# A change to a kernel

A Trainium2 kernel in raw Bass for eight cores. Each change is traced through the code before it is run; then its result is given, and at the end why.

## The inputs

From the reference program:

~~~python
kernel_name = 'mk_adj_ffn_d1_adj_r2_0e735d'
~~~

The reference program's inputs, by name, type and shape, before any split over the cores:

~~~text
x: float32 [32, 256, 128]
adj: float32 [256, 256]
L0_gnn_Wg0: float32 [128, 128]
L0_gnn_bg0: float32 [128]
L0_gnn_Wg1: float32 [128, 128]
L0_gnn_bg1: float32 [128]
L0_gnn_Wih: float32 [4, 512, 128]
L0_gnn_Whh: float32 [4, 512, 128]
L0_gnn_bih: float32 [4, 512]
L0_gnn_bhh: float32 [4, 512]
L0_ffn_router_w: float32 [32, 128]
L0_ffn_router_b: float32 [32]
L0_ffn_W1: float32 [32, 128, 32]
L0_ffn_b1: float32 [32, 32]
L0_ffn_W2: float32 [32, 32, 128]
L0_ffn_b2: float32 [32, 128]
~~~

## The kernel

This version passes the check below. Parts that the changes do not touch are left out, as marked.

~~~python
from contextlib import ExitStack
import numpy as np
import concourse.bass as bass
from concourse import mybir
F32 = mybir.dt.float32
F32R = mybir.dt.float32r
BF16 = mybir.dt.bfloat16
ALU = mybir.AluOpType
ACT = mybir.ActivationFunctionType
AX = mybir.AxisListType
NCORES = 8
P = 128
GB = 4
T = 256
KT = T // P
TOK = GB * T
PAIR = 2
HALF = PAIR * T
EPS = 1e-5
QUAD = 32
RANK1 = 3 * QUAD
UNPICKED = -1e30
I_, F_, G_, O_ = 0, 1, 2, 3
# ... lines 24 to 28 left out
BUFFER = [0, 3, 2, 1, 0, 2, 0]
WIDEST = T // 3 * GB
HI_ON_SCALAR = []
def batches(k):
    if k < PAIR0:
        return slice(k, k + 1)
    return slice(0, GB) if k == REST else slice(PAIR * (k - PAIR0), PAIR * (k - PAIR0) + PAIR)
def width(k, i):
    return (T // STREAMS[k][i][0]) * (batches(k).stop - batches(k).start)
# ... lines 38 to 47 left out
def gates_until(k, i, q):
    return sum(len(gates_of(k, s)) for _, s in STREAMS[k][:i]) + gates_of(k, STREAMS[k][i][1]).index(q) + 1
def products_until(k, i, q):
    s = STREAMS[k][i][1]
    mates = [m for m in gates_of(k, s) if gate_place(k, m)[0] == gate_place(k, q)[0]]
    return sum(len(gates_of(k, s)) for _, s in STREAMS[k][:i]) + max(products_of(k, s).index(m) for m in mates) + 1
# ... lines 54 to 63 left out
BTILES = 2
# ... lines 65 to 67 left out
def final_after(t):
    return max(p for p in range(1, MP + 1) if t % p == p - 1 and t < T // p * p)
def token_order():
    order = [(b, 6 * a + 4 * c) for b in range(GB) for a in range(32) for c in range(2)]
    for b in range(GB):
        order += [(b, 6 * a + 4 * c) for a in range(32, 42) for c in range(2)] + [(b, 252)]
    for u in range(GB // PAIR):
        bs = range(PAIR * u, PAIR * u + PAIR)
        order += [(b, 12 * a + 1 + 8 * c) for a in range(21) for c in range(2) for b in bs] + [(b, 253) for b in bs]
    for p in (3, 4):
        order += [(b, t) for t in range(T) if final_after(t) == p for b in range(GB)]
    assert len(set(order)) == TOK == NBLOCK * BLOCK
    assert all(final_after(t) == 1 for _, t in order[:BLOCK]) and all(final_after(t) <= 2 for _, t in order[:2 * BLOCK])
# ... lines 81 to 104 stand in the diff
    EPT = P // HE
    TILES = TOK // P
    assert EQ == 8 and HE == 32 and E == 32
    ctx = ExitStack()
    with ctx:
        def sb(name, shape, dt=F32):
            return ctx.enter_context(nc.sbuf_tensor(name, shape, dt))
        def sem(name):
            return ctx.enter_context(nc.semaphore(name))
        def sems(name, n):
            return [sem(f"{name}{i}") for i in range(n)]
        def hi_lo(name, shape):
# ... lines 117 to 123 stand in the diff
        zeros = sb("zeros", [P, HALF], BF16)
        rank = sb("rank", [P, E])
        warm = sb("warm", [P, 1])
# ... lines 127 to 143 stand in the diff
        b1_sel = sb("b1_sel", [4 * E, E, HE], BF16)
        st1 = sb("st1", [P, TILES, 6])
# ... lines 146 to 152 stand in the diff
        hp_hi, hp_lo = hi_lo("hp", [P, GB, 2, T // 2])
        hs_hi, hs_lo = hi_lo("hs", [P, 2, WIDEST])
        gact = sb("gact", [P, 4, 4, WIDEST])
        lw_raw = gact[:, :, :, :].rearrange("p u q n -> p (u q n)")[:, 0:len(LSTM_WEIGHTS) * 4 * P].rearrange("p (j g) -> p j g", g=4 * P)
        cell, tc = sb("cell", [P, 4, WIDEST]), sb("tc", [P, 4, WIDEST])
        ig, fc, hf = (sb(name, [P, 2, WIDEST]) for name in ("ig", "fc", "hf"))
        h_of_p1 = sb("h_of_p1", [P, GB, T])
        h_of_p2 = sb("h_of_p2", [P, 2, HALF // 2])
        h_of_p3 = sb("h_of_p3", [P, T // 3 * GB])
        h_of_p4 = sb("h_of_p4", [P, T // 4 * GB])
        x2T = sb("x2T", [P, TOK])
        st2 = sb("st2", [P, TILES, 6])
# ... lines 165 to 171 stand in the diff
        oh4 = sb("oh4", [P, BTILES, 4 * E], BF16)
        ohT = sb("ohT", [4 * E, TOK], BF16)
        NHM = 4
        hm_hi, hm_lo = ([sb(f"hm_{part}{n}", [P, HALF], F32R) for n in range(NHM)] for part in ("hi", "lo"))
# ... lines 176 to 195 stand in the diff
        h_hi_ready, hf_ready, h_lo_ready = sems("h_hi_ready", NSTREAM), sems("hf_ready", NSTREAM), sems("h_lo_ready", NSTREAM)
        x2T_ready = sems("x2T_ready", NBLOCK)
        x2_ready, ln2_stat, ln2_moments, ln2_var, ln2_rstd = (sem(n) for n in ("x2_ready", "ln2_stat", "ln2_moments", "ln2_var", "ln2_rstd"))
        xn2_ready, xn2T_ready, xn2T_hi_ready, xn2T_lo_ready = (sem(n) for n in ("xn2_ready", "xn2T_ready", "xn2T_hi_ready", "xn2T_lo_ready"))
        logits_ready, pick_step, oh_ready, ohT_ps_ready, ohT_ready = (sem(n) for n in ("logits_ready", "pick_step", "oh_ready", "ohT_ps_ready", "ohT_ready"))
        mid_ready, hm_hi_ready, hm_lo_ready, hm_used = sem("mid_ready"), sem("hm_hi_ready"), sem("hm_lo_ready"), sem("hm_used")
# ... lines 202 to 208 stand in the diff
            p = STREAMS[k][i][0]
            return hb[:, s:s + p * (T // p - 1) + 1:p, batches(k)]
        def as_tokens(flat, k):
            if k < PAIR0:
                return flat.rearrange("p (w r) -> p r w", r=2)
            if k < REST:
                return flat.rearrange("p (b w) -> p w b", b=PAIR)
            return flat.rearrange("p (t b) -> p t b", b=GB)
        def is_last(k, i):
# ... lines 218 to 232 left out
        def gate_ps(k, i, q):
            n, at = gate_place(k, q)
            return bank[n][:, at:at + width(k, i)]
        def cols(k):
            return slice(k * BLOCK, k * BLOCK + BLOCK)
        def tiles(k):
            return range(k * BTILES, k * BTILES + BTILES)
        def mid_bank(k, j):
            return bank[j] if k == NBLOCK - 1 else mid_ps[j % 2]
        W1_AT, W2_AT, R_AT = 0, E * HE, 2 * E * HE
        RB_AT = HE + P
        PIECE = E * HE // 2
        block = ctx.enter_context(nc.Block())
        @block.sync
        def _(sp):
            x_v = x_nat_d.rearrange("s (j d) -> s j d", d=P)
            lw_v = lstm_w_d.rearrange("h (j g) -> h j g", g=4 * P)
            for u in range(GB):
# ... lines 251 to 260 stand in the diff
                sp.dma_start(lw_raw[:, j, :], lw_v[:, j, :]).then_inc(lw_loaded[p - 1], 16)
            sp.dma_start(xT[:, :], xT_d).then_inc(xT_loaded, 16)
            sp.dma_start(ew_raw[:, :], expert_w_d).then_inc(ew_loaded, 16)
            sp.dma_start(eb_raw[:, :], expert_b_d).then_inc(eb_loaded, 16)
            for k in range(NBLOCK):
                sp.wait_ge(out_ready, k + 1)
                sp.dma_start(out_d[:, cols(k)], out_sb[:, cols(k)]).then_inc(stored, 16)
            sp.wait_ge(stored, 16 * NBLOCK)
        @block.gpsimd
# ... lines 270 to 288 stand in the diff
                pool.wait_ge(moments, count)
                nc.gpsimd.tensor_tensor(ve[:, at], mv[:, at, 1], eps[:, at], ALU.add).then_inc(var_done, 1)
                pool.wait_ge(var_done, count)
                nc.gpsimd.tensor_tensor(rs[:, at], ve[:, at], half_neg[:, at], ALU.pow).then_inc(rstd, 1)
            def weight_lo(j):
                pool.wait_ge(lw_hi_made, j + 1)
                nc.gpsimd.tensor_tensor(lw_lo[:, j, :], lw_raw[:, j, :], lw_hi[:, j, :].bitcast(F32),
                                        ALU.subtract).then_inc(lw_lo_made[j], 1)
            def expert_lo(n):
                pool.wait_ge(ew_hi_made, n + 1)
                c = slice(n * PIECE, n * PIECE + PIECE)
# ... lines 300 to 302 left out
            def mask_experts():
                pool.wait_ge(const_made, 1)
                nc.gpsimd.affine_select(out=b1_sel[:, :, :], in_=zeros[:, 0:HE].unsqueeze(1).to_broadcast([4 * E, E, HE]),
                                        compare_op=ALU.is_equal, fill=UNPICKED, base=-3 * E,
                                        pattern=[[-1, E], [0, HE]], channel_multiplier=1).then_inc(mask_made, 1)
            def add_x(k, at, n, h, view=lambda v: v):
                nc.gpsimd.tensor_tensor(view(x2T[:, at:at + n]), h, view(xT[:, at:at + n]), ALU.add)\
                    .then_inc(x2T_ready[k], 1)
            def even_tokens(n):
                for b in range(GB):
# ... lines 313 to 326 left out
            def x2_final_p2(u):
                pool.wait_ge(hf_ready[PAIR0 + u], 2)
                h = h_of_p2[:, u, :]
                at = BLOCK + 21 * GB + 86 * u
# ... lines 331 to 334 left out
            def x2_final_p3():
# ... lines 336 to 339 left out
                add_x(2, at + 252, GB, h_of_p3[:, 336:340])
            def unit(name):
                kind, n = name[:2], name[2:]
                if name == "const":
                    constants()
                elif kind == "lp":
                    u = int(n)
                    power(ve1, ln1_var[u], rs1, mv1, ln1_moments[u], 1, slice(u * KT, u * KT + KT), ln1_rstd[u])
                elif kind == "lw":
                    weight_lo(int(n))
                elif name == "gbias":
                    pool.wait_ge(lb_loaded, 16)
                    nc.gpsimd.tensor_tensor(gbias[:, :], lb_raw[:, 0, :], lb_raw[:, 1, :], ALU.add).then_inc(gbias_made, 1)
                elif kind == "ew":
                    expert_lo(int(n))
                elif name == "mask":
# ... lines 356 to 364 left out
                elif kind == "e4":
                    x2_final_p3()
                else:
                    k = int(name[1])
                    power(ve2, ln2_var, rs2, mv2, ln2_moments, k + 1, slice(tiles(k).start, tiles(k).stop), ln2_rstd)
# ... lines 370 to 372 left out
        def _(pe):
# ... lines 374 to 377 left out
            def keep_warm():
                pe.wait_ge(const_made, 1)
                for _ in range(N_WARM):
                    nc.tensor.matmul(bank[6][:, :], zeros[:, 0:P], zeros[:, :], start=True, stop=True)
            def fill(n, at):
                for _ in range(n):
                    nc.tensor.matmul(bank[at][:, 0:T], zeros[:, 0:P], zeros[:, 0:T], start=True, stop=True)
            def adjacency(o, src):
# ... lines 386 to 417 stand in the diff
                mates = [m for m in range(4) if gate_place(k, m)[0] == gate_place(k, q)[0]]
                used = [gates_until(k, n, m) for n in range(i) for m in mates if m in gates_of(k, STREAMS[k][n][1])]
                if used:
                    pe.wait_ge(gate_done[k], max(used))
                elif k == PAIR1:
                    pe.wait_ge(gate_done[1], 3)
                elif k == REST:
                    for u in (PAIR0, PAIR1):
# ... lines 426 to 435 left out
            def gates_x(k, i):
                p, s = STREAMS[k][i]
                w = LSTM_WEIGHTS.index(f"ih{p}")
                pe.wait_ge(const_made, N_CONST)
# ... lines 440 to 444 left out
                if p == 1:
                    pe.wait_ge(gnn_hi[k], 3)
# ... lines 447 to 457 left out
                wc = lambda q: slice(q * P, q * P + P)
                gates = products_of(k, s)
                if not whole:
                    for q in gates:
                        gate_is_free(k, i, q)
                        first_of_bank = k == REST or gate_place(k, q)[1] == 0
                        three(out(q), lw_hi[:, w, wc(q)], lw_lo[:, w, wc(q)], r_hi, r_lo, first_of_bank, False)
                    return
                early = (I_,) if p == 1 else gates if k == REST else gates[:2]
                for q in early:
                    gate_is_free(k, i, q)
                    nc.tensor.matmul(out(q), lw_hi[:, w, wc(q)], r_hi, start=True, stop=False)
                    nc.tensor.matmul(out(q), lw_lo[:, w, wc(q)], r_hi, start=False, stop=False)
# ... lines 471 to 477 stand in the diff
                    else:
                        gate_is_free(k, i, q)
                        three(out(q), lw_hi[:, w, wc(q)], lw_lo[:, w, wc(q)], r_hi, r_lo, True, True).then_inc(gate_ready[k], 1)
            def gates_h(k, i):
                p, s = STREAMS[k][i]
                w, N, u = LSTM_WEIGHTS.index(f"hh{p}"), width(k, i), BUFFER[k]
                pe.wait_ge(lw_lo_made[w], 1)
                pe.wait_ge(h_hi_ready[k], i)
                for q in products_of(k, s):
                    c = slice(q * P, q * P + P)
# ... lines 488 to 490 left out
                for q in products_of(k, s):
                    c = slice(q * P, q * P + P)
                    nc.tensor.matmul(gate_ps(k, i, q), lw_hi[:, w, c], hs_lo[:, u // 2, 0:N],
                                     start=False, stop=(k == REST or q in (O_, G_))).then_inc(gate_ready[k], 1)
            def to_rows(src):
                for n in range(BTILES):
                    mm = nc.tensor.transpose(misc_ps[:, n * P:n * P + P], src(n), ident[:, :])
                return mm
# ... lines 499 to 503 left out
            def expert(kind, k, j=None):
# ... lines 505 to 513 left out
                elif kind == "x":
                    pe.wait_ge(xn2_ready, k + 1)
                    to_rows(lambda n: xn2[:, tiles(k)[n], :]).then_inc(xn2T_ready, 1)
                elif kind == "l":
                    pe.wait_ge(const_made, N_CONST)
# ... lines 519 to 522 left out
                    nc.tensor.matmul(o, ones16[:, :], eb_cat[:, RB_AT:RB_AT + 2 * E].unsqueeze(1).to_broadcast([3 * E, BTILES, 2 * E]),
                                     start=True, stop=False)
                    for n in range(BTILES):
                        t = slice(k * BLOCK + n * P, k * BLOCK + n * P + P)
                        nc.tensor.matmul(o[:, n, :], xn2T_hi[:, t], router[:, :, :].rearrange("p r e -> p (r e)"), start=False, stop=False)
                        mm = nc.tensor.matmul(o[:, n, 0:E], xn2T_lo[:, t], router[:, 0, :], start=False, stop=n == BTILES - 1)
                    mm.then_inc(logits_ready, 1)
                elif kind == "o":
                    pe.wait_ge(oh_ready, k + 1)
                    o16 = misc_ps[:, :].bitcast(BF16)
                    for n in range(BTILES):
                        mm = nc.tensor.transpose(o16[0:4 * E, n * P:n * P + P], oh4[:, n, :], ident16[:, :])
                    mm.then_inc(ohT_ps_ready, 1)
                elif kind == "w":
                    pe.wait_ge(const_made, N_CONST)
# ... lines 538 to 540 left out
                    for n in range(QP):
                        w = slice(W1_AT + (j * QP + n) * P, W1_AT + (j * QP + n) * P + P)
                        three(mid_bank(k, j)[:, n * BLOCK:n * BLOCK + BLOCK], ew_hi[:, w], ew_lo[:, w], xn2T_hi[:, cols(k)],
                              xn2T_lo[:, cols(k)], n == 0, False)
                elif kind == "b":
# ... lines 546 to 551 left out
                    for n in range(QP):
                        o = mid_bank(k, j)[:, n * BLOCK:n * BLOCK + BLOCK]
                        e = slice((j * QP + n) * EPT, (j * QP + n) * EPT + EPT)
                        w = slice(W1_AT + (j * QP + n) * P, W1_AT + (j * QP + n) * P + P)
                        mm = nc.tensor.matmul(o, b1_sel[:, e, :].rearrange("p e h -> p (e h)"), ohT[:, cols(k)],
                                              start=not ahead, stop=ahead and n == QP - 1)
                        if not ahead:
                            mm = three(o, ew_hi[:, w], ew_lo[:, w], xn2T_hi[:, cols(k)], xn2T_lo[:, cols(k)], False, True)
                    mm.then_inc(mid_ready, 1)
                else:
# ... lines 562 to 565 left out
                        pe.wait_ge(eb_cat_made, 3)
                        nc.tensor.matmul(o, eb_cat[:, HE:HE + P], ohT[0:3 * E, cols(k)], start=True, stop=False)
                    pe.wait_ge(hm_lo_ready, i + 1)
                    for n in range(QP):
                        q, c = j * QP + n, slice(n * BLOCK, n * BLOCK + BLOCK)
                        w = slice(W2_AT + q * P, W2_AT + q * P + P)
                        pe.wait_ge(ew_lo_made[w.start // PIECE], 1)
                        mm = three(o, ew_hi[:, w], ew_lo[:, w], hm_hi[i % NHM][:, c], hm_lo[i % NHM][:, c], False, q == EQ - 1)
                    mm.then_inc(hm_used, 1)
# ... lines 575 to 585 stand in the diff
                elif name[0] == "H":
                    gates_h(int(name[1]), int(name[2]))
                else:
                    expert(name[1], int(name[2]), *[int(j) for j in name[3:]])
            for name in ORDER["PE"].split():
                unit(name)
        @block.scalar
        def _(act):
            def hi_of(dst, src):
# ... lines 595 to 610 stand in the diff
                        rows = slice(E * r, E * r + E)
                        nc.scalar.copy(eb_cat[rows, 0:RB_AT + E], eb_part[rows, r, :]).then_inc(eb_cat_made, 1)
                elif name[:2] == "lw":
                    j = int(name[2])
                    act.wait_ge(lw_loaded[(j + 1) // 2], 16)
                    hi_of(lw_hi[:, j, :], lw_raw[:, j, :]).then_inc(lw_hi_made, 1)
                elif name[:2] == "ev":
                    n = int(name[2])
                    for b in range(GB):
                        act.wait_ge((h_hi_ready, h_lo_ready)[n][b], 1)
                    whole, by_batch = ((hb_hi, hp_hi), (hb_lo, hp_lo))[n]
                    hi_of(whole[:, 0::2, :], by_batch[:, :, 0, :].rearrange("p b w -> p w b").bitcast(F32)).then_inc(even_made[n], 1)
                else:
                    act.wait_ge(ew_loaded, 16)
                    n = int(name[2])
                    c = slice(n * PIECE, n * PIECE + PIECE)
                    if n == 0:
# ... lines 628 to 639 stand in the diff
            def raw_weights_under(k):
                first, last = BUFFER[k] * 4 * WIDEST, BUFFER[k] * 4 * WIDEST + O_ * WIDEST + T - 1
                return min(last // (4 * P) + 1, len(LSTM_WEIGHTS)) if first < len(LSTM_WEIGHTS) * 4 * P else 0
            def gates(k, i):
                p, s = STREAMS[k][i]
                N = width(k, i)
                for q in gates_of(k, s):
                    act.wait_ge(gate_ready[k], products_until(k, i, q))
                    b = 4 * (p - 1) + q
                    nc.scalar.activation(gact[:, BUFFER[k], q, 0:N], gate_ps(k, i, q), ACT.Tanh if q == G_ else ACT.Sigmoid,
                                         bias=gbias[:, b:b + 1]).then_inc(gate_done[k], 1)
            def h_hi(k, i):
                whole, shaped, hi, _ = h_of_step(k, i)
                act.wait_ge(hf_ready[k], i + 1)
                hi_of(hi, shaped(whole)).then_inc(h_hi_ready[k], 1)
# ... lines 655 to 658 left out
            def expert(kind, k, j=None):
                if kind == "x":
                    act.wait_ge(xn2T_ready, k + 1)
                    hi_of(xn2T_hi[:, cols(k)], misc_ps[:, 0:BLOCK]).then_inc(xn2T_hi_ready, 1)
                elif kind == "o":
                    act.wait_ge(ohT_ps_ready, k + 1)
                    nc.scalar.copy(ohT[:, cols(k)], misc_ps[:, :].bitcast(BF16)[0:4 * E, 0:BLOCK]).then_inc(ohT_ready, 1)
                else:
                    i = k * EQ // QP + j
                    act.wait_ge(mid_ready, i + 1)
                    if i >= NHM:
# ... lines 670 to 676 stand in the diff
                elif name[0] == "G":
                    if int(name[1]) < PAIR0:
                        act.wait_ge(gbias_made, 1)
                        for j in range(raw_weights_under(int(name[1]))):
                            act.wait_ge(lw_lo_made[j], 1)
                    gates(int(name[1]), int(name[2]))
                elif name[0] == "T":
                    cell_tanh(int(name[1]), int(name[2]))
                elif name[0] == "E":
# ... lines 686 to 691 left out
        def _(dve):
            def lo_of(dst, src, hi):
                return nc.vector.tensor_tensor(dst, src, hi.bitcast(F32), ALU.subtract)
            def relu_lo_of(dst, src, hi):
                return nc.vector.scalar_tensor_tensor(out=dst, in0=src, scalar=0.0, in1=hi.bitcast(F32), op0=ALU.max,
                                                      op1=ALU.subtract)
            def moments(src, st, mv, which, stat, count, done):
                for j, s in which:
                    last = nc.vector.bn_stats(st[:, j, :], src(s))
                last.then_inc(stat, 1)
                dve.wait_ge(stat, count)
                for j, _ in which:
                    last = nc.vector.bn_aggr(mv[:, j, :], st[:, j, :])
                last.then_inc(done, 1)
            def normalize(dst, src, mv, rs, which):
                for j, s in which:
                    last = nc.vector.tensor_scalar(dst[:, j, :], src(s), mv[:, j, 0:1], rs[:, j:j + 1], ALU.subtract, ALU.mult)
                return last
            def head(name):
                u = int(name[-1]) if name[-1].isdigit() else None
                kind = name[:2]
                if kind == "ls":
# ... lines 714 to 724 stand in the diff
                elif kind == "ew":
                    dve.wait_ge(ew_hi_made, u + 1)
                    c = slice(u * PIECE, u * PIECE + PIECE)
# ... lines 728 to 737 stand in the diff
                    nc.vector.tensor_copy(b1_sel[0:3 * E, :, :], eb_cat[:, 0:HE].unsqueeze(1).to_broadcast([3 * E, E, HE]))\
                        .then_inc(b1_made, 1)
                elif kind == "eb":
                    r = u // 2
                    src = eb_raw[:, :] if r == 0 else eb_rest[:, r - 1, :]
                    dve.wait_ge(eb_loaded, 16)
                    if u > 0:
                        dve.wait_ge(eb_step, u)
                    if u % 2 == 0:
# ... lines 747 to 762 stand in the diff
                    relu_lo_of(hin_lo[:, b, :], bank[2 * b + 1][:, 0:T], hin_hi[:, b, :]).then_inc(gnn_lo[b], 1)
            def new_cell(k, i):
                p, s = STREAMS[k][i]
                u, N = BUFFER[k], width(k, i)
                gate = lambda q: gact[:, u, q, 0:N]
                dve.wait_ge(gate_done[k], max(gates_until(k, i, q) for q in (I_, G_)))
                if s == 0:
                    nc.vector.tensor_tensor(cell[:, u, 0:N], gate(I_), gate(G_), ALU.mult).then_inc(cell_ready[k], 1)
                    return
                nc.vector.tensor_tensor(ig[:, u // 2, 0:N], gate(I_), gate(G_), ALU.mult).then_inc(prod_ready[k], 1)
                dve.wait_ge(gate_done[k], gates_until(k, i, F_))
                nc.vector.tensor_tensor(fc[:, u // 2, 0:N], gate(F_), cell[:, u, 0:N], ALU.mult).then_inc(prod_ready[k], 1)
                dve.wait_ge(prod_ready[k], 2 * later_steps(k, i))
                nc.vector.tensor_tensor(cell[:, u, 0:N], ig[:, u // 2, 0:N], fc[:, u // 2, 0:N], ALU.add).then_inc(cell_ready[k], 1)
            def new_h(k, i):
# ... lines 778 to 781 left out
                if (k, i) == LAST_STEP:
                    nc.vector.tensor_tensor(h_final(k, i), o, c, ALU.mult).then_inc(hf_ready[k], 1)
                    return
                whole, shaped, hi, _ = h_of_step(k, i)
                if (k, i) not in HI_ON_SCALAR:
                    nc.vector.tensor_tensor(hi, shaped(o), shaped(c), ALU.mult).then_inc(h_hi_ready[k], 1)
                nc.vector.tensor_tensor(whole, o, c, ALU.mult).then_inc(hf_ready[k], 1)
            def rest_of_h(k, i):
                dve.wait_ge(hf_ready[k], i + 1)
                if (k, i) == LAST_STEP:
                    dve.wait_ge(xT_loaded, 16)
                    nc.vector.tensor_tensor(x2T[:, cols(NBLOCK - 1)], h_final(k, i), xT[:, cols(NBLOCK - 1)], ALU.add)\
# ... lines 794 to 797 left out
                lo_of(lo, shaped(whole), hi).then_inc(h_lo_ready[k], 1)
            def pick(kind, k):
                ts = slice(tiles(k).start, tiles(k).stop)
                N_STEP = 5
                done = lambda n: N_STEP * k + n
                if kind == "p":
                    parts = misc_ps[:, 0:BTILES * 2 * E].rearrange("p (n r e) -> p n r e", r=2, e=E)
                    dve.wait_ge(logits_ready, k + 1)
                    nc.vector.tensor_reduce(logits[:, ts, :], parts.rearrange("p n r e -> p n e r"), AX.X, ALU.add).then_inc(pick_step, 1)
# ... lines 807 to 809 left out
                elif kind == "c":
                    dve.wait_ge(pick_step, done(2))
                    for j in tiles(k):
                        nc.vector.scalar_tensor_tensor(out=cand[:, j, :], in0=logits[:, j, :], scalar=lmax[:, j:j + 1], in1=rank[:, :],
                                                       op0=ALU.is_ge, op1=ALU.mult).then_inc(pick_step, 1)
# ... lines 815 to 817 left out
                else:
                    dve.wait_ge(pick_step, done(5))
                    by_part = [P, BTILES, 4, E]
                    nc.vector.tensor_tensor(oh4[:, :, :].rearrange("p n (r e) -> p n r e", e=E),
                                            cand[:, ts, :].unsqueeze(2).to_broadcast(by_part),
                                            best[:, ts].unsqueeze(2).unsqueeze(3).to_broadcast(by_part), ALU.is_equal).then_inc(oh_ready, 1)
            def expert(kind, k, j=None):
                rows = [(t, n) for n, t in enumerate(tiles(k))]
                by_tile = lambda n: misc_ps[:, n * P:n * P + P]
                if kind == "s":
                    dve.wait_ge(x2_ready, k + 1)
                    moments(by_tile, st2, mv2, rows, ln2_stat, k + 1, ln2_moments)
                elif kind == "n":
                    dve.wait_ge(ln2_rstd, k + 1)
                    dve.wait_ge(ln2_moments, k + 1)
                    normalize(xn2, by_tile, mv2, rs2, rows).then_inc(xn2_ready, 1)
                elif kind == "x":
                    dve.wait_ge(xn2T_hi_ready, k + 1)
                    lo_of(xn2T_lo[:, cols(k)], misc_ps[:, 0:BLOCK], xn2T_hi[:, cols(k)]).then_inc(xn2T_lo_ready, 1)
                elif kind in "pgcrh":
                    pick(kind, k)
                elif kind == "m":
                    i = k * EQ // QP + j
                    dve.wait_ge(hm_hi_ready, i + 1)
                    relu_lo_of(hm_lo[i % NHM][:, :], mid_bank(k, j)[:, :], hm_hi[i % NHM][:, :]).then_inc(hm_lo_ready, 1)
                else:
                    dve.wait_ge(hm_used, EQ // QP * (k + 1))
                    dve.wait_ge(x2T_ready[k], X2T_PIECES[k])
# ... lines 846 to 852 stand in the diff
                elif name[0] == "K":
                    new_h(int(name[1]), int(name[2]))
                elif name[0] == "L":
                    rest_of_h(int(name[1]), int(name[2]))
                elif name[0] == "E":
                    expert(name[1], int(name[2]), *[int(j) for j in name[3:]])
                else:
                    head(name)
            for name in ORDER["DVE"].split():
                unit(name)
def kernel(x, adj, L0_gnn_Wg0, L0_gnn_bg0, L0_gnn_Wg1, L0_gnn_bg1, L0_gnn_Wih, L0_gnn_Whh, L0_gnn_bih, L0_gnn_bhh,
# ... lines 864 to 868 left out
    E, _, HE = np.asarray(L0_ffn_W1).shape
    assert B == GB * NCORES and x.shape[1] == T and D == P
    def on_rows(v, n, rows):
        a = np.zeros((rows, len(v)), np.asarray(v).dtype)
        a[0:n * QUAD:QUAD] = v
        return a
    flip = lambda w: np.asarray(w).T
    wih, whh = np.asarray(L0_gnn_Wih), np.asarray(L0_gnn_Whh)
    by_gate = lambda b: np.asarray(b).reshape(MP, 4, P).transpose(2, 0, 1).reshape(P, 4 * MP)
    shared = {
        "adjT": flip(adj).reshape(KT, P, T).transpose(1, 0, 2).reshape(P, KT * T),
# ... lines 880 to 889 left out
    order = np.array([b * T + t for b, t in token_order()])
    maps = []
    for c in range(NCORES):
        own = x[c * GB:(c + 1) * GB]
        arrays = {
            "x_nat": own.reshape(GB * KT, P, D).transpose(1, 0, 2).reshape(P, TOK),
            "xT": own.reshape(TOK, D)[order].T,
# ... lines 897 to 900 left out
    names = ["x_nat", "xT", "adjT", "gnn_w", "lstm_w", "lstm_b", "expert_w", "expert_b"]
# ... lines 902 to 906 left out
    for c in range(NCORES):
        y[c, order] = res.results[c]["out_x"].T
    return y.reshape(B, T, D)
~~~

## The check

Each version is built for the chip and then run in the instruction-level simulator with its race detector on. The run must end, and the outputs must be finite and agree with the reference within bounds. A version can fail by a data race, a semaphore race, a deadlock, NaN or inf, wrong values, a read of memory that it has not written, or a refusal by the build. The simulator fills memory that was never written with NaN and refuses most reads of bytes that still belong to an earlier tile.

## Change 1, to the kernel above

~~~diff
--- before.py
+++ after.py
@@ -81,24 +81,22 @@
     return order
 ORDER = {
     "PE":
-        "warm y0 rs y1 w0 w1 v0 v1 y3 z0 y2 w3 z1 v3 a0 z3 a1 a3 w2 v2 X10 X30 z2 X00 a2 X20 X40 X50 Et0 X41 H41 X51 "
-        "Ex0 H51 El0 Ew01 Ew00 X60 Eo0 X61 Et1 Eb00 H61 Eb01 X62 Ex1 Eb02 Eb03 El1 H62 Eq00 Eo1 Eq01 Eb10 Eb11 X63 "
-        "Eq02 X64 Et2 Eq03 H64 Eb12 Ex2 X65 El2 H65 Eb13 Eq10 Eo2 X66 H66 Eq11 Eb20 Eq12 Eq13 Eb21 Et3 Eb22 Eq20 Eb23 "
-        "Ex3 Eq21 El3 Ew30 Ew31 Eq22 Eo3 Eq23 Eb30 Eb31 Eb32 Eb33 Eq30 Eq31 Eq32 Eq33",
+        "warm bb t0 wc w0 t1 w1 y0 t3 t2 y1 w3 z0 w2 z1 y3 a0 z3 a1 y2 a3 X10 X30 z2 X00 a2 X20 X40 X50 Et0 X41 H41 X51 "
+        "Ex0 H51 El0 Ew01 Ew00 X60 Eo0 X61 Et1 Eb00 H61 Eb01 X62 Ex1 Eb02 Eb03 El1 H62 Eq00 Eo1 Eq01 Eb10 Eb11 X63 Eq02 "
+        "X64 Et2 Eq03 H64 Eb12 Ex2 X65 El2 H65 Eb13 Eq10 Eo2 X66 H66 Eq11 Eb20 Eq12 Eq13 Eb21 Et3 Eb22 Eq20 Eb23 Ex3 Eq21 "
+        "El3 Ew30 Ew31 Eq22 Eo3 Eq23 Eb30 Eb31 Eb32 Eb33 Eq30 Eq31 Eq32 Eq33",
     "ACT":
-        "table loads bg0 sums y0 y1 lw0 lw1 w0 w1 lw2 lw3 y3 lw4 lw5 w3 y2 a0 lw6 a1 a3 w2 ew0 G10 G30 T10 G00 a2 T00 "
-        "T30 ew1 G20 T20 G40 T40 G50 eb T50 G41 Ex0 T41 G51 T51 G60 T60 Eo0 Em00 G61 Em01 T61 Ex1 Em02 ew2 ew3 Em03 "
-        "G62 Eo1 T62 Em10 Em11 G63 T63 G64 Ex2 T64 Em12 G65 Em13 T65 Eo2 G66 T66 Em20 Em21 Em22 Ex3 Em23 Eo3 Em30 "
-        "Em31 Em32 Em33",
+        "loads table bb t0 wc t1 y0 t3 t2 y1 lw0 y3 lw1 lw2 lw3 a0 lw4 a1 lw5 y2 a3 lw6 ew0 G10 G30 T10 G00 a2 T00 T30 "
+        "ew1 G20 T20 G40 T40 G50 eb T50 G41 Ex0 T41 G51 T51 G60 T60 Eo0 Em00 G61 Em01 T61 Ex1 Em02 ew2 ew3 Em03 G62 Eo1 "
+        "T62 Em10 Em11 G63 T63 G64 Ex2 T64 Em12 G65 Em13 T65 Eo2 G66 T66 Em20 Em21 Em22 Ex3 Em23 Eo3 Em30 Em31 Em32 Em33",
     "DVE":
-        "ls0 ln0 ls1 ls2 ln1 ls3 gb ln2 sums ln3 z0 lw1 lw3 z1 lw2 lw5 z3 lw0 a1 lw4 a3 eb0 lw6 eb1 a0 C10 z2 eb2 C30 "
-        "K10 C00 L10 a2 K00 L00 K30 C20 L30 eb3 K20 L20 eb4 C40 Es0 K40 C50 L40 En0 K50 C41 L50 Ex0 K41 Ep0 C51 Eg0 "
-        "L41 K51 L51 Ec0 Er0 Eh0 C60 b1 K60 Es1 L60 Em00 En1 C61 Em01 Ex1 K61 L61 Em02 Ep1 Eg1 Ec1 Em03 Er1 Eh1 C62 "
-        "K62 L62 C63 Em10 K63 Es2 L63 Em11 En2 C64 Ex2 K64 Ep2 L64 Eg2 Ec2 Er2 Ef0 Eh2 C65 K65 L65 Em12 Em13 C66 K66 "
-        "L66 Em20 Ef1 Es3 Em21 En3 Em22 Ex3 Em23 Ep3 Eg3 Ec3 Er3 Eh3 Ef2 Em30 Em31 Em32 Em33 Ef3",
+        "ls0 ls1 w0 ls3 w1 ls2 w3 z0 w2 lw0 z1 lw1 lw2 a0 lw3 z3 a1 lw4 z2 eb0 a3 lw5 eb1 lw6 C10 eb2 C30 K10 C00 L10 a2 "
+        "K00 L00 K30 C20 L30 eb3 K20 L20 eb4 C40 Es0 K40 C50 L40 En0 K50 C41 L50 Ex0 K41 Ep0 C51 Eg0 L41 K51 L51 Ec0 Er0 "
+        "Eh0 C60 b1 K60 Es1 L60 Em00 En1 C61 Em01 Ex1 K61 L61 Em02 Ep1 Eg1 Ec1 Em03 Er1 Eh1 C62 K62 L62 C63 Em10 K63 Es2 "
+        "L63 Em11 En2 C64 Ex2 K64 Ep2 L64 Eg2 Ec2 Er2 Ef0 Eh2 C65 K65 L65 Em12 Em13 C66 K66 L66 Em20 Ef1 Es3 Em21 En3 "
+        "Em22 Ex3 Em23 Ep3 Eg3 Ec3 Er3 Eh3 Ef2 Em30 Em31 Em32 Em33 Ef3",
     "Pool":
-        "const mask lp0 lp1 gbias lp2 lp3 ew0 e11 e13 e10 e12 e20 ev0 p0 ev1 e30 e23 e21 e22 e31 p1 ew1 ew2 ew3 e4 p2 "
-        "p3",
+        "const mask lp0 lp1 gbias lp2 lp3 ew0 e11 e13 e10 e12 e20 ev0 p0 ev1 e30 e23 e21 e22 e31 p1 ew1 ew2 ew3 e4 p2 p3",
 }
 def gnn_lstm_moe(nc, x_nat_d, xT_d, adjT_d, gnn_w_d, lstm_w_d, lstm_b_d, expert_w_d, expert_b_d, out_d, E, HE):
     EQ = E * HE // P
@@ -117,7 +115,7 @@
             return sb(name + "_hi", shape, F32R), sb(name + "_lo", shape, F32R)
         ident = sb("ident", [P, P])
         ident16 = sb("ident16", [P, P], BF16)
-        ones = sb("ones", [P, P])
+        ones_row = sb("ones_row", [1, P])
         ones16 = sb("ones16", [3 * E, P], BF16)
         half_neg = sb("half_neg", [P, TILES])
         eps = sb("eps", [P, TILES])
@@ -127,17 +125,19 @@
         x_nat = sb("x_nat", [P, TILES, P])
         xT = sb("xT", [P, TOK])
         adj_raw = sb("adj_raw", [P, KT * T])
-        gw_raw = sb("gw_raw", [P, 3 * P])
+        gw_raw = sb("gw_raw", [P, 2 * P])
         lb_raw = sb("lb_raw", [P, 2, 4 * MP])
         eb_raw = sb("eb_raw", [3 * E, HE + P + E])
-        bg0_rows = sb("bg0_rows", [P, P], F32R)
-        bg1_all = sb("bg1_all", [P, P])
+        center = sb("center", [P, P])
+        wc = sb("wc", [P, P])
+        bias_row = sb("bias_row", [1, 2 * P])
+        bias_all = sb("bias_all", [P, 2 * P])
+        x_t = sb("x_t", [P, GB, T])
         lw_hi, lw_lo = hi_lo("lw", [P, 7, 4 * P])
         ew_hi, ew_lo = hi_lo("ew", [P, 2 * E * HE])
         router = sb("router", [P, 2, E], F32R)
         ew_raw = sb("ew_raw", [P, 2 * E * HE + E])
         gbias = sb("gbias", [P, 4 * MP])
-        sums = sb("sums", [P, T], F32R)
         eb_rest = sb("eb_rest", [3 * E, 2, HE + P + E])
         eb_part = sb("eb_part", [3 * E, 3, HE + P + E], BF16)
         eb_cat = sb("eb_cat", [3 * E, HE + P + 2 * E], BF16)
@@ -146,7 +146,6 @@
         mv1 = sb("mv1", [P, TILES, 2])
         ve1 = sb("ve1", [P, TILES])
         rs1 = sb("rs1", [P, TILES])
-        xn = sb("xn", [P, TILES, P])
         yz, h1 = sb("yz", [P, GB, T]), sb("h1", [P, GB, T])
         hin_hi, hin_lo = hi_lo("hin", [P, GB, T])
         hb_hi, hb_lo = hi_lo("hb", [P, T, GB])
@@ -165,7 +164,7 @@
         mv2 = sb("mv2", [P, TILES, 2])
         ve2 = sb("ve2", [P, TILES])
         rs2 = sb("rs2", [P, TILES])
-        xn2 = xn
+        xn2 = sb("xn2", [P, TILES, P])
         xn2T_hi, xn2T_lo = hi_lo("xn2T", [P, TOK])
         logits, cand = sb("logits", [P, TILES, E]), sb("cand", [P, TILES, E])
         lmax, best = sb("lmax", [P, TILES]), sb("best", [P, TILES])
@@ -176,20 +175,18 @@
         out_sb = x_nat[:, :, :].rearrange("p j d -> p (j d)")
         bank = [ctx.enter_context(nc.psum_tensor(f"bank{n}", [P, HALF], F32)) for n in range(8)]
         misc_ps, mid_ps, acc_ps = bank[4], bank[5:7], bank[7]
-        row_ps = bank[7]
+        wc_ps, bias_ps = bank[7], bank[5]
         x_loaded = sems("x_loaded", GB)
-        adj_loaded, wg0_loaded, gw_loaded, lb_loaded, bg1_loaded = (sem(n) for n in ("adj_loaded", "wg0_loaded", "gw_loaded", "lb_loaded", "bg1_loaded"))
+        adj_loaded, wg0_loaded, gw_loaded, lb_loaded, bias_loaded = (sem(n) for n in ("adj_loaded", "wg0_loaded", "gw_loaded", "lb_loaded", "bias_loaded"))
         lw_loaded = sems("lw_loaded", 4)
         ew_loaded, eb_loaded, xT_loaded = sem("ew_loaded"), sem("eb_loaded"), sem("xT_loaded")
         const_made = sem("const_made")
-        bg0_hi_made = sem("bg0_hi_made")
+        wc_ready, wc_made, bias_ready, bias_made = (sem(n) for n in ("wc_ready", "wc_made", "bias_ready", "bias_made"))
         lw_hi_made, lw_lo_made = sem("lw_hi_made"), sems("lw_lo_made", len(LSTM_WEIGHTS))
         ew_hi_made, ew_lo_made = sem("ew_hi_made"), sems("ew_lo_made", 4)
         gbias_made = sem("gbias_made")
-        gb_made, row_sums, sums_hi_made, sums_made = sem("gb_made"), sem("row_sums"), sem("sums_hi_made"), sem("sums_made")
         eb_step, eb_cat_made, mask_made, b1_made = (sem(n) for n in ("eb_step", "eb_cat_made", "mask_made", "b1_made"))
         ln1_stat, ln1_moments, ln1_var, ln1_rstd = (sems(n, GB) for n in ("ln1_stat", "ln1_moments", "ln1_var", "ln1_rstd"))
-        xn_made = sems("xn_made", GB)
         gnn_ready, gnn_hi, gnn_lo = (sems(n, GB) for n in ("gnn_ready", "gnn_hi", "gnn_lo"))
         gate_ready, gate_done = sems("gate_ready", NSTREAM), sems("gate_done", NSTREAM)
         prod_ready, cell_ready, tanh_ready = sems("prod_ready", NSTREAM), sems("cell_ready", NSTREAM), sems("tanh_ready", NSTREAM)
@@ -202,7 +199,7 @@
         out_ready = sem("out_ready")
         stored = sem("stored")
         even_made = sems("even_made", 2)
-        N_CONST = 12
+        N_CONST = 14
         N_WARM = 11
         X2T_PIECES = [4, 12, 2, 1]
         def in_tokens(hb, k, i, s):
@@ -251,10 +248,10 @@
                 j = slice(u * KT, u * KT + KT)
                 sp.dma_start(x_nat[:, j, :], x_v[:, j, :]).then_inc(x_loaded[u], 16)
                 if u == 0:
+                    sp.dma_start(gw_raw[:, 0:P], gnn_w_d[:, 0:P]).then_inc(wg0_loaded, 16)
                     sp.dma_start(adj_raw[:, :], adjT_d).then_inc(adj_loaded, 16)
-                elif u == 1:
-                    sp.dma_start(gw_raw[:, 0:P], gnn_w_d[:, 0:P]).then_inc(wg0_loaded, 16)
-            sp.dma_start(gw_raw[:, P:3 * P], gnn_w_d[:, P:3 * P]).then_inc(gw_loaded, 16)
+                elif u == 2:
+                    sp.dma_start(gw_raw[:, P:2 * P], gnn_w_d[:, P:2 * P]).then_inc(gw_loaded, 16)
             sp.dma_start(lb_raw[:, :, :], lstm_b_d.rearrange("h (a g) -> h a g", a=2)).then_inc(lb_loaded, 16)
             for p in range(1, MP + 1):
                 j = slice(max(0, 2 * p - 3), 2 * p - 1)
@@ -270,19 +267,19 @@
         def _(pool):
             def constants():
                 nc.gpsimd.memset(zeros[:, :], 0.0).then_inc(const_made, 1)
-                pool.wait_ge(const_made, 1)
                 nc.gpsimd.memset(ident[:, :], 0.0).then_inc(const_made, 1)
-                nc.gpsimd.memset(ones[:, :], 1.0).then_inc(const_made, 1)
+                nc.gpsimd.memset(center[:, :], -1.0 / P).then_inc(const_made, 1)
+                nc.gpsimd.memset(ones_row[:, :], 1.0).then_inc(const_made, 1)
+                nc.gpsimd.memset(warm[:, :], 0.0).then_inc(const_made, 1)
                 nc.gpsimd.memset(eps[:, :], EPS).then_inc(const_made, 1)
                 nc.gpsimd.memset(half_neg[:, :], -0.5).then_inc(const_made, 1)
                 nc.gpsimd.memset(ident16[:, :], 0.0).then_inc(const_made, 1)
+                pool.wait_ge(const_made, 8)
+                for m, diagonal in ((ident, 1.0), (center, 1.0 - 1.0 / P), (ident16, 1.0)):
+                    nc.gpsimd.affine_select(out=m[:, :], in_=m[:, :], compare_op=ALU.not_equal, fill=diagonal, base=0,
+                                            pattern=[[-1, P]], channel_multiplier=1).then_inc(const_made, 1)
                 nc.gpsimd.iota(rank[:, :], pattern=[[-1, E]], base=E, channel_multiplier=0,
                                allow_small_or_imprecise_dtypes=True).then_inc(const_made, 1)
-                pool.wait_ge(const_made, 7)
-                for m in (ident, ident16):
-                    nc.gpsimd.affine_select(out=m[:, :], in_=m[:, :], compare_op=ALU.not_equal, fill=1.0, base=0,
-                                            pattern=[[-1, P]], channel_multiplier=1).then_inc(const_made, 1)
-                nc.gpsimd.memset(warm[:, :], 0.0).then_inc(const_made, 1)
                 nc.gpsimd.memset(ones16[:, :], 1.0).then_inc(const_made, 1)
                 nc.gpsimd.memset(eb_cat[:, RB_AT + E:RB_AT + 2 * E], 0.0).then_inc(const_made, 1)
             def power(ve, var_done, rs, mv, moments, count, at, rstd):
@@ -386,32 +383,37 @@
                 for k in range(KT):
                     mm = nc.tensor.matmul(o, src(k), adj_raw[:, k * T:k * T + T], start=(k == 0), stop=(k == KT - 1))
                 return mm
-            def row_sum():
-                pe.wait_ge(const_made, 3)
-                pe.wait_ge(adj_loaded, 16)
-                adjacency(row_ps[:, 0:T], lambda k: ones[:, :]).then_inc(row_sums, 1)
+            def center_weight():
+                pe.wait_ge(const_made, 10)
+                pe.wait_ge(wg0_loaded, 16)
+                nc.tensor.matmul(wc_ps[:, 0:P], center[:, :], gw_raw[:, 0:P], start=True, stop=True).then_inc(wc_ready, 1)
+            def bias_on_rows():
+                pe.wait_ge(const_made, 4)
+                pe.wait_ge(bias_loaded, 16)
+                nc.tensor.matmul(bias_ps[:, 0:2 * P], ones_row[:, :], bias_row[:, :], start=True, stop=True).then_inc(bias_ready, 1)
             def gnn(kind, b):
-                even, odd = bank[2 * b][:, 0:T], bank[2 * b + 1][:, 0:T]
-                if kind == "y":
+                even, odd = bank[2 * b], bank[2 * b + 1][:, 0:T]
+                if kind == "t":
+                    pe.wait_ge(const_made, 9)
+                    pe.wait_ge(x_loaded[b], 16)
+                    for j in range(KT):
+                        mm = nc.tensor.transpose(even[:, j * P:j * P + P], x_nat[:, b * KT + j, :], ident[:, :])
+                elif kind == "w":
+                    pe.wait_ge(wc_made, 1)
+                    pe.wait_ge(gnn_hi[b], 1)
+                    for j in range(KT):
+                        mm = nc.tensor.matmul(even[:, T + j * P:T + j * P + P], x_t[:, b, j * P:j * P + P], wc[:, :], start=True, stop=True)
+                elif kind == "y":
                     pe.wait_ge(adj_loaded, 16)
-                    pe.wait_ge(xn_made[b], 1)
-                    mm = adjacency(even, lambda k: xn[:, b * KT + k, :])
-                elif kind == "v":
-                    pe.wait_ge(gb_made, 1)
-                    pe.wait_ge(sums_made, 1)
-                    mm = nc.tensor.matmul(odd, bg0_rows[:, :], sums[:, :], start=False, stop=True)
-                elif kind == "w":
-                    pe.wait_ge(wg0_loaded, 16)
-                    pe.wait_ge(gnn_hi[b], 1)
-                    nc.tensor.matmul(odd, gw_raw[:, 0:P], yz[:, b, :], start=True, stop=False)
-                    return
+                    pe.wait_ge(gnn_lo[b], 1)
+                    mm = adjacency(odd, lambda k: yz[:, b, k * P:k * P + P])
                 elif kind == "z":
                     pe.wait_ge(gw_loaded, 16)
                     pe.wait_ge(gnn_hi[b], 2)
                     for j in range(KT):
                         mm = nc.tensor.matmul(even[:, j * P:j * P + P], h1[:, b, j * P:j * P + P], gw_raw[:, P:2 * P], start=True, stop=True)
                 else:
-                    pe.wait_ge(gnn_lo[b], 1)
+                    pe.wait_ge(gnn_lo[b], 2)
                     mm = adjacency(odd, lambda k: yz[:, b, k * P:k * P + P])
                 mm.then_inc(gnn_ready[b], 1)
             def gate_is_free(k, i, q):
@@ -471,7 +473,7 @@
                 if p > 1:
                     h_there(h_lo_ready, k, i)
                 else:
-                    pe.wait_ge(gnn_lo[k], 2)
+                    pe.wait_ge(gnn_lo[k], 3)
                 for q in gates:
                     if q in early:
                         nc.tensor.matmul(out(q), lw_hi[:, w, wc(q)], r_lo, start=False, stop=True).then_inc(gate_ready[k], 1)
@@ -575,11 +577,13 @@
             def unit(name):
                 if name == "warm":
                     keep_warm()
-                elif name == "rs":
-                    row_sum()
+                elif name == "wc":
+                    center_weight()
+                elif name == "bb":
+                    bias_on_rows()
                 elif name[:2] == "fi":
                     fill(int(name[2:-1]), int(name[-1]))
-                elif name[0] in "yvwza" and len(name) == 2:
+                elif name[0] in "twyza" and len(name) == 2:
                     gnn(name[0], int(name[1]))
                 elif name[0] == "X":
                     gates_x(int(name[1]), int(name[2]))
@@ -595,16 +599,16 @@
                 return nc.scalar.copy(dst, src)
             def setup(name):
                 if name == "loads":
-                    nc.scalar.dma_start(bg1_all[:, :], gnn_w_d[0:1, 3 * P:4 * P].to_broadcast([P, P])).then_inc(bg1_loaded, 16)
+                    nc.scalar.dma_start(bias_row[:, :], gnn_w_d[0:1, 2 * P:4 * P]).then_inc(bias_loaded, 16)
                 elif name == "table":
-                    act.wait_ge(const_made, 10)
+                    act.wait_ge(const_made, 5)
                     nc.scalar.activation(warm[:, :], warm[:, :], ACT.Sigmoid)
-                elif name == "bg0":
-                    act.wait_ge(gw_loaded, 16)
-                    hi_of(bg0_rows[:, :], gw_raw[:, 2 * P:3 * P]).then_inc(bg0_hi_made, 1)
-                elif name == "sums":
-                    act.wait_ge(row_sums, 1)
-                    hi_of(sums[:, :], row_ps[:, 0:T]).then_inc(sums_hi_made, 1)
+                elif name == "wc":
+                    act.wait_ge(wc_ready, 1)
+                    nc.scalar.copy(wc[:, :], wc_ps[:, 0:P]).then_inc(wc_made, 1)
+                elif name == "bb":
+                    act.wait_ge(bias_ready, 1)
+                    nc.scalar.copy(bias_all[:, :], bias_ps[:, 0:2 * P]).then_inc(bias_made, 1)
                 elif name == "eb":
                     act.wait_ge(eb_step, 5)
                     for r in range(3):
@@ -628,12 +632,11 @@
                         hi_of(router[:, 0, :], ew_raw[:, R_AT:R_AT + E])
                     hi_of(ew_hi[:, c], ew_raw[:, c]).then_inc(ew_hi_made, 1)
             def gnn(kind, b):
-                n = "ywza".index(kind) + 1
-                src = bank[2 * b + (kind in "wa")][:, 0:T]
-                act.wait_ge(gnn_ready[b], n)
-                if kind == "y":
-                    nc.scalar.copy(yz[:, b, :], src).then_inc(gnn_hi[b], 1)
-                elif kind == "w":
+                src = bank[2 * b + (kind in "ya")][:, 0:T]
+                act.wait_ge(gnn_ready[b], "twyza".index(kind) + 1)
+                if kind == "t":
+                    nc.scalar.copy(x_t[:, b, :], src).then_inc(gnn_hi[b], 1)
+                elif kind == "y":
                     nc.scalar.activation(h1[:, b, :], src, ACT.Relu).then_inc(gnn_hi[b], 1)
                 else:
                     nc.scalar.activation(hin_hi[:, b, :], src, ACT.Relu).then_inc(gnn_hi[b], 1)
@@ -670,7 +673,7 @@
                         act.wait_ge(hm_used, i - NHM + 1)
                     nc.scalar.activation(hm_hi[i % NHM][:, :], mid_bank(k, j)[:, :], ACT.Relu).then_inc(hm_hi_ready, 1)
             def unit(name):
-                if name[0] in "ywa" and len(name) == 2:
+                if name[0] in "tya" and len(name) == 2:
                     gnn(name[0], int(name[1]))
                 elif name[0] == "J":
                     h_hi(int(name[1]), int(name[2]))
@@ -714,11 +717,6 @@
                     dve.wait_ge(x_loaded[u], 16)
                     moments(lambda j: x_nat[:, j, :], st1, mv1, [(j, j) for j in range(u * KT, u * KT + KT)],
                             ln1_stat[u], 1, ln1_moments[u])
-                elif kind == "ln":
-                    dve.wait_ge(ln1_rstd[u], 1)
-                    dve.wait_ge(ln1_moments[u], 1)
-                    normalize(xn, lambda j: x_nat[:, j, :], mv1, rs1, [(j, j) for j in range(u * KT, u * KT + KT)])\
-                        .then_inc(xn_made[u], 1)
                 elif kind == "lw":
                     dve.wait_ge(lw_hi_made, u + 1)
                     lo_of(lw_lo[:, u, :], lw_raw[:, u, :], lw_hi[:, u, :]).then_inc(lw_lo_made[u], 1)
@@ -728,10 +726,6 @@
                     if u == 0:
                         lo_of(router[:, 1, :], ew_raw[:, R_AT:R_AT + E], router[:, 0, :])
                     lo_of(ew_lo[:, c], ew_raw[:, c], ew_hi[:, c]).then_inc(ew_lo_made[u], 1)
-                elif name == "gb":
-                    dve.wait_ge(bg0_hi_made, 1)
-                    row = slice(QUAD, 2 * QUAD)
-                    lo_of(bg0_rows[row, :], gw_raw[row, 2 * P:3 * P], bg0_rows[row, :]).then_inc(gb_made, 1)
                 elif name == "b1":
                     dve.wait_ge(mask_made, 1)
                     dve.wait_ge(eb_cat_made, 3)
@@ -747,16 +741,21 @@
                         nc.vector.tensor_copy(eb_part[:, r, :], src).then_inc(eb_step, 1)
                     else:
                         nc.vector.tensor_tensor(eb_rest[:, r, :], src, eb_part[:, r, :], ALU.subtract).then_inc(eb_step, 1)
-                else:
-                    dve.wait_ge(sums_hi_made, 1)
-                    row = slice(2 * QUAD, RANK1)
-                    lo_of(sums[row, :], row_ps[row, 0:T], sums[row, :]).then_inc(sums_made, 1)
             def gnn(kind, b):
-                if kind == "z":
-                    dve.wait_ge(gnn_ready[b], 3)
-                    dve.wait_ge(bg1_loaded, 16)
+                even = bank[2 * b]
+                if kind == "w":
+                    dve.wait_ge(bias_made, 1)
+                    dve.wait_ge(ln1_rstd[b], 1)
+                    dve.wait_ge(gnn_ready[b], 2)
+                    for j in range(KT):
+                        n = b * KT + j
+                        last = nc.vector.scalar_tensor_tensor(out=yz[:, b, j * P:j * P + P], in0=even[:, T + j * P:T + j * P + P], scalar=rs1[:, n:n + 1],
+                                                              in1=bias_all[:, 0:P], op0=ALU.mult, op1=ALU.add)
+                    last.then_inc(gnn_lo[b], 1)
+                elif kind == "z":
+                    dve.wait_ge(gnn_ready[b], 4)
                     by_tile = lambda v: v.rearrange("p (j h) -> p j h", j=KT)
-                    nc.vector.tensor_tensor(by_tile(yz[:, b, :]), by_tile(bank[2 * b][:, 0:T]), bg1_all[:, :].unsqueeze(1).to_broadcast([P, KT, P]),
+                    nc.vector.tensor_tensor(by_tile(yz[:, b, :]), by_tile(even[:, 0:T]), bias_all[:, P:2 * P].unsqueeze(1).to_broadcast([P, KT, P]),
                                             ALU.add).then_inc(gnn_lo[b], 1)
                 else:
                     dve.wait_ge(gnn_hi[b], 3)
@@ -846,7 +845,7 @@
                     nc.vector.scalar_tensor_tensor(out=out_sb[:, cols(k)], in0=acc_ps[:, 0:BLOCK], scalar=0.0, in1=x2T[:, cols(k)],
                                                    op0=ALU.max, op1=ALU.add).then_inc(out_ready, 1)
             def unit(name):
-                if name[0] in "za" and len(name) == 2:
+                if name[0] in "wza" and len(name) == 2:
                     gnn(name[0], int(name[1]))
                 elif name[0] == "C":
                     new_cell(int(name[1]), int(name[2]))
~~~

### Trace

**Step 1. The diff, hunk by hunk.**
- `ORDER`: new unit lists for PE, ACT and DVE; Pool keeps its units.
- `ones` becomes `ones_row` [1,128].
- `gw_raw` shrinks to 2P. `center`, `wc`, `bias_row`, `bias_all` and `x_t` are added; `bg0_rows`, `bg1_all` and `sums` go.
- `xn` is removed and `xn2` gets its own storage.
- `wc_ps` is bank 7 and `bias_ps` is bank 5. Semaphores `wc_*` and `bias_*` come in; the row-sum and `xn_made` ones go. `N_CONST` is 14.
- SP: `gw_raw` columns 0:P load after x0, P:2P after x2.
- Pool `constants()` is reordered, with one wait for 8.
- PE: `center_weight`, `bias_on_rows` and gnn kinds t, w, y, z, a; the `gnn_lo[k]` wait in `gates_x` goes from 2 to 3.
- ACT: units `bb`, `wc`, and gnn t, y, a.
- DVE: `ln`, `gb` and `sums` go; w is added; z waits for `gnn_ready[b]` 4.

**Step 2. Do the constant counts agree?** zeros 1, ident 2, center 3, ones_row 4, warm 5, eps 6, half_neg 7, ident16 8, then `pool.wait_ge(const_made, 8)`. The selects give ident 9, center 10, ident16 11; then iota 12, ones16 13, eb_cat 14. The consumers wait for 9 (transpose), 10 (`center_weight`), 4 (`bias_on_rows`), 5 (`table`) and `N_CONST` 14. Each matches its producer. The in-place selects come after the wait for 8, so they do not lean on Pool program order.

**Step 3. Is the space enough?** In bytes per partition:
- constants, rank, warm: 2756
- x_nat, xT: 8192
- adj, gw, lb, eb_raw: 3968
- center, wc, both bias buffers, x_t: 7168
- lw and ew pairs: 45056
- router, ew_raw, gbias: 8640
- eb_rest, eb_part, eb_cat, b1_sel: 5184
- LN1 statistics: 320
- yz, h1, hin, hb, hp: 32768
- hs, gact, cell, tc, ig, fc, hf: 46240
- the h_of buffers: 8528
- x2T, statistics, xn2, xn2T: about 16704
- logits through ohT: about 4672
- hm: 16384

The total is about 206580, against about 208 KiB. The printed buffers fit.

**Step 4. Are the new operands legal and written first?** `bias_row` is loaded by `gnn_w_d[0:1, 2 * P:4 * P]`. Row 0 of the first half was the source of the hi row of the old `bg0_rows`, and row 0 of the second half was the old bg1 source. The host lines that build `gnn_w` are left out, but the old reads imply that content. The K=1 matmul `ones_row` × `bias_row` writes 256 columns of bank 5, within one bank. DVE w takes one tensor input from PSUM and one from SBUF (`bias_all`), plus a pointer scalar, all starting at partition 0. That respects the limit of one PSUM tensor input in the Trainium skill's PSUM page.

**Step 5. Is the algebra kept?** `center` is I − 1/128 and symmetric, so `wc` is the centred W0. `x_t.T @ wc`, times the row's rstd, plus bg0 is the normalized row times W0 plus bias. The adjacency product in y then carries bias times row sum, which the removed v unit supplied. ReLU gives h1 as before.

**Step 6. Can two engines meet in one PSUM bank?** For b=0:
- PE t writes bank 0 columns 0:256, and ACT t reads them after `gnn_ready` 1.
- PE w writes columns 256:512 only after `gnn_hi[0]` 1, so the ACT read is over.
- DVE w reads after `gnn_ready` 2, and y waits for `gnn_lo` 1.
- z rewrites bank 0 after `gnn_hi` 2, which follows y.

For b=2, y2 writes bank 5. Its `gnn_lo[2]` comes from DVE w2, which waits for `bias_made`, so the ACT copy of the bias is over. For b=3, y3 writes bank 7, and w3 ahead of it waited for `wc_made`. t3 reuses bank 6 after the warm-up matmuls, also on PE. No collision is left here.

**Step 7. Is `yz` overwritten too soon?** DVE z writes `yz` after `gnn_ready[b]` 4. PE matmuls complete in program order, so y has finished reading. a waits for `gnn_lo` 2, the z write. This closes.

**Step 8. Gnn counts.** `gnn_ready`: t1, w2, y3, z4, a5, and ACT's `"twyza".index(kind) + 1` agrees. `gnn_hi`: t1, y2, a3. `gnn_lo`: w1, z2, a3, all three from DVE. The new wait for 3 in `gates_x` therefore means that DVE a has run.

**Step 9. Do the three orders let every wait be met?** The front of each list:
- PE: `... z3 a1 y2 a3 X10 X30 z2 X00 a2`
- DVE: `... a0 lw3 z3 a1 lw4 z2 eb0 a3 lw5`
- ACT: `... a1 lw5 y2 a3 lw6 ew0 G10 G30`

Early trips: DVE w0 needs t0, wc and w0 on PE, the bias from ACT, and lp0 from Pool. PE y0 needs DVE w0. DVE ls3 then w1 is served by PE w1, which stands ahead of y0. z0, z1 and z3 on PE precede anything that needs a later DVE unit. PE a1 needs `gnn_lo[1]` 2 from DVE z1, which is ahead.

X10 waits for `gnn_lo[1]` 3. DVE a1 stands before DVE z2, so X10 passes.

**Step 10. X30.** Stream 3 is a single-batch stream (`k < PAIR0`), and its `gates_x` indexes `gnn_hi[k]`. STREAMS itself and the definition of `whole` are in left-out lines. There is no H30, yet G30 waits for `gate_ready[3]`, and the non-whole branch never increments it. X30 therefore takes the whole branch with p=1 and reaches `pe.wait_ge(gnn_lo[k], 3)` with k=3.

The third increment of `gnn_lo[3]` is DVE a3. On DVE it stands behind z2, whose first line is `dve.wait_ge(gnn_ready[b], 4)` with b=2. PE t2, w2 and y2 give 3; the fourth is PE z2. PE z2 comes straight after X30 in PE's list.

**Step 11. Does anything break the cycle?** No other engine increments `gnn_ready[2]` or `gnn_lo[3]`. PE sits in X30 with `gnn_lo[3]` = 2, and DVE sits in z2 with `gnn_ready[2]` = 3. The Trainium skill's TensorE page lets only LDWEIGHTS be pulled ahead, while matmuls keep program order, so z2 cannot overtake. The VectorE queue is strict FIFO. In the old lists DVE had a3 well before z2 (`a1 lw4 a3 ... C10 z2`), so the same PE order was satisfiable. The new DVE list moves z2 ahead of a3.

**Step 12. Remaining places.** `xn2` no longer aliases anything. The local lambda `wc` in `gates_x` shadows only inside that function. Dispatch is clean: "wc" and "bb" are tested before the one-letter kinds on PE, and fall to `setup` on ACT.

**Step 13. Weighing.** The only fault found is the cycle PE X30 → DVE a3 → behind DVE z2 → PE z2 → behind X30. It holds on every schedule, and no race or wrong operand was found ahead of it. The forecast is a deadlock in the head of the kernel.

Verdict before the run: it deadlocks (chance of passing: 3 in 100).

### Result

The version deadlocked.

~~~text
DeadlockException: Deadlock detected!
simulate(): machine quiescent with 23 timeline(s) still parked — deadlock:
  core 0 I-1133: parked on SemWait { wait: SyncWait { sync_type: semaphore, id: 127, ant_name: Some("lw_lo_made5"), wait_mode: sem_ge_imm, wait_value: Some(1), wait_reg: None }, receive_overhead_ns: 4 }
  core 0 I-125: parked on SemWait { wait: SyncWait { sync_type: semaphore, id: 210, ant_name: Some("hf_ready1"), wait_mode: sem_ge_imm, wait_value: Some(1), wait_reg: None }, receive_overhead_ns: 8 }
  core 0 I-1412: parked on SemWait { wait: SyncWait { sync_type: semaphore, id: 157, ant_name: Some("gnn_ready2"), wait_mode: sem_ge_imm, wait_value: Some(4), wait_reg: None }, receive_overhead_ns: 7 }
  core 0 I-297: parked on SemWait { wait: SyncWait { sync_type: semaphore, id: 166, ant_name: Some("gnn_lo3"), wait_mode: sem_ge_imm, wait_value: Some(3), wait_reg: None }, receive_overhead_ns: 29 }
[cut]
~~~

## Trying a fix

Steps 10 and 11 found this fault: `gnn_lo3` at 3 is the wait in PE's X30, and `gnn_ready2` at 4 is the one in DVE's z2. `lw_lo_made5` is ACT's G30, held because DVE's lw5 stands behind z2. The message is cut. DVE's a3 must precede z2.

~~~diff
--- before.py
+++ after.py
@@ -91,5 +91,5 @@
         "T62 Em10 Em11 G63 T63 G64 Ex2 T64 Em12 G65 Em13 T65 Eo2 G66 T66 Em20 Em21 Em22 Ex3 Em23 Eo3 Em30 Em31 Em32 Em33",
     "DVE":
-        "ls0 ls1 w0 ls3 w1 ls2 w3 z0 w2 lw0 z1 lw1 lw2 a0 lw3 z3 a1 lw4 z2 eb0 a3 lw5 eb1 lw6 C10 eb2 C30 K10 C00 L10 a2 "
+        "ls0 ls1 w0 ls3 w1 ls2 w3 z0 w2 lw0 z1 lw1 lw2 a0 lw3 z3 a1 lw4 a3 eb0 z2 lw5 eb1 lw6 C10 eb2 C30 K10 C00 L10 a2 "
         "K00 L00 K30 C20 L30 eb3 K20 L20 eb4 C40 Es0 K40 C50 L40 En0 K50 C41 L50 Ex0 K41 Ep0 C51 Eg0 L41 K51 L51 Ec0 Er0 "
         "Eh0 C60 b1 K60 Es1 L60 Em00 En1 C61 Em01 Ex1 K61 L61 Em02 Ep1 Eg1 Ec1 Em03 Er1 Eh1 C62 K62 L62 C63 Em10 K63 Es2 "
~~~

DVE's a3 needs only PE's and ACT's a3, both ahead of X30 and G30. X30 then ends, PE z2 serves DVE z2, and lw5 releases G30. Counts and space stay unchanged. From C10 on, the DVE order matches the old one apart from z2. The remaining risk is a race or a value error in the later part that the deadlock hid; the left-out bank placement limits certainty, but a pass is likely. Chance of passing: 88 in 100.

The patched version passed the check.

The pass confirms that `a3 eb0 z2` on DVE ends the deadlock, and that no second fault shows in the simulator; the patched version was not run on a chip. It cures the fault and adds no wait: PE's z2 follows X30, which needs a3 anyway. `raw_weights_under(3)` is 6, so G30 waits up to `lw_lo_made[5]`, which DVE's lw5 raises. "DVE's a3 must precede z2" holds only while PE keeps `X30 z2`; moving z2 ahead of X30 on PE is another place.

## Why change 1 failed

The deciding rule comes from the printed lists and waits together with the in-order queues: by the Trainium skill's TensorE page the VectorE queue is strict FIFO, and TensorE keeps its matmuls in order. A wait can then be met only if its producer's list can reach the producer first. The earlier kernel had the same `X10 X30 z2` on PE, but its DVE list had a3 before z2. A chip would hang too by that rule (not run).

The trace in hindsight. The forecast was right, and by the real cause. Steps 10 and 11 decided it and hold.

Step 10 had to infer the whole branch and stream 3's p = 1, because the lines that set them are left out; the message bears out that X30's wait was reached. Step 4 rested on unseen host lines for the bias rows, and step 6 walked only b = 0 in full. The deadlock itself settles neither; the patched version keeps those lines and gives right values in the simulator.

To carry over. When a change reorders per-engine unit lists, follow each wait to its producer's place in the other in-order list, and check that nothing ahead of that producer waits, directly or through a third engine, for a unit standing behind the waiter.
